# A change to a kernel

A Trainium2 kernel in raw Bass. Each change is traced through the code before it is run; then its result is given, and at the end why.

## The inputs

From the reference program:

~~~python
kernel_name = 'mk_gps_d2_gnn_r8_052da7'
~~~

The reference program's inputs, by name, type and shape:

~~~text
x: float32 [6250, 256]
src: int32 [200000]
dst: int32 [200000]
edge_type_8: int32 [200000]
L0_gnn_Wp: float32 [256, 256]
L0_gnn_a_src: float32 [1, 8, 32]
L0_gnn_a_trg: float32 [1, 8, 32]
L0_gnn_Wskip: float32 [256, 256]
L0_gnn_bias: float32 [256]
L0_mix_Wq: float32 [256, 256]
L0_mix_Wk: float32 [256, 256]
L0_mix_Wv: float32 [256, 256]
L0_mix_Wm: float32 [256, 256]
L0_mix_W1: float32 [512, 512]
L0_mix_W2: float32 [512, 256]
L0_mix_g1: float32 [256]
L0_mix_b1: float32 [256]
L0_mix_g2: float32 [256]
L0_mix_b2: float32 [256]
L0_ffn_W_fx: float32 [256, 512]
L0_ffn_b_fx: float32 [512]
L0_ffn_W_x: float32 [256, 512]
L0_ffn_b_x: float32 [512]
L0_ffn_W_slice: float32 [64, 64]
L0_ffn_b_slice: float32 [64]
L0_ffn_W_q: float32 [64, 64]
L0_ffn_W_k: float32 [64, 64]
L0_ffn_W_v: float32 [64, 64]
L0_ffn_W_out: float32 [512, 256]
L0_ffn_b_out: float32 [256]
L0_ffn_temperature: float32 [1, 8, 1, 1]
L1_gnn_weight: float32 [8, 256, 256]
L1_gnn_bias: float32 [256]
L1_mix_Wqkv: float32 [768, 256]
L1_mix_bqkv: float32 [768]
L1_mix_Wproj: float32 [256, 256]
L1_mix_bproj: float32 [256]
L1_mix_temperature: float32 [1, 8, 1, 1]
L1_ffn_gate_w: float32 [256, 8]
L1_ffn_gate_b: float32 [8]
L1_ffn_W1: float32 [8, 256, 512]
L1_ffn_b1: float32 [8, 512]
L1_ffn_W2: float32 [8, 512, 256]
L1_ffn_b2: float32 [8, 256]
~~~

## The kernel

This version passes the check below. Parts that the changes do not touch are left out, as marked.

~~~python
import struct
from contextlib import ExitStack
import concourse.bass as bass
from concourse import mybir
ALU = mybir.AluOpType
ACT = mybir.ActivationFunctionType
AX = mybir.AxisListType
F32 = mybir.dt.float32
BF16 = mybir.dt.bfloat16
I32 = mybir.dt.int32
I16 = mybir.dt.int16
RMAX = bass.bass_isa.ReduceOp.max
N, C, E = 6250, 256, 200000
P = 125
NT = N // P
H, D = 8, 32
EC = E // P
LANES = 128
# ... lines 19 to 24 left out
LN_EPS = 1e-5
NEG = -1e30
R = 8
# ... lines 28 to 53 left out
    sb = m.sb
    m.ident = sb("ident", [128, 128], F32)
    m.ones = sb("ones", [128, 128], F32)
    m.count_p = sb("count_p", [128, P], F32)
# ... lines 58 to 61 left out
        def _(pool):
            pool.memset(m.ident[:, :], 0.0).then_inc(m.s_const, 1)
            pool.memset(m.ones[:, :], 1.0).then_inc(m.s_const, 1)
            pool.memset(m.ones3[:, :], 1.0)
            pool.iota(m.count_p[:, :], [[1, P]], base=0, channel_multiplier=0,
                      allow_small_or_imprecise_dtypes=True)
            pool.wait_ge(m.s_const, 2)
            pool.affine_select(out=m.ident[:, :], in_=m.ident[:, :], compare_op=ALU.not_equal, fill=1.0,
                               base=0, pattern=[[-1, 128]], channel_multiplier=1)
# ... lines 71 to 83 left out
def row_sums(dve, m, n):
    dve.bn_stats(m.tmp[:, 6 * n:6 * n + 6], m.x[:, n, :])
def row_statistics(nc, m, mean, rstd, tmp, name):
    six = tmp[:, 0:NT * 6].rearrange("p (t s) -> p t s", s=6)
    d = tmp[:, NT * 6:NT * 7]
    v = tmp[:, NT * 7:NT * 8]
    s_var, s_std = m.sem(f"s_var_{name}"), m.sem(f"s_std_{name}")
# ... lines 91 to 105 left out
        def _(act):
            act.wait_ge(s_var, 1)
            act.activation(v, v, ACT.Sqrt).then_inc(s_std, 1)
# ... lines 109 to 111 left out
FS = 2048
# ... lines 113 to 133 left out
        def _(pool):
            pool.iota(p_i[:, :], [[0, 1]], base=0, channel_multiplier=1).then_inc(s_iota, 1)
            pool.iota(m.spare_no[:, :, :], [[0, NT], [128, 2]], base=0, channel_multiplier=1).then_inc(s_iota, 1)
            pool.iota(m.spare_node[:, :, :], [[128, NT], [0, 2]], base=NOBODY, channel_multiplier=0).then_inc(s_iota, 1)
# ... lines 138 to 155 left out
def sorts_and_rows(nc, m, a, row_i, node_f):
    with ExitStack() as ctx:
        sb, ps, sem = m.scope(nc, ctx)
        bits = lambda x: x.bitcast(I32)
        Q = FS // 4
# ... lines 161 to 167 left out
        s_fill, s_node_t, s_src = sem("se_s_fill"), sem("se_s_node_t"), sem("se_s_src")
# ... lines 169 to 172 left out
        p_t, p_a, p_b, p_kv = (ps(f"rowbank{k}", [128, 512]) for k in range(4))
# ... lines 174 to 176 left out
        s_xn, s_tr, s_xt, s_mb, s_ma, s_kmin, s_kexp, s_sc, s_kv, s_mkv, s_act, s_blocks = (sem("pr_" + x) for x in (
            "s_xn", "s_tr", "s_xt", "s_mb", "s_ma", "s_kmin", "s_kexp", "s_sc", "s_kv", "s_mkv", "s_act", "s_blocks"))
        s_out = [sem(f"pr_s_out{u}") for u in range(2)]
        s_q, s_min, s_exp, s_qf, s_num, s_mn, s_tm, s_mt, s_o, s_var, s_std, s_norm, s_xm, s_tz, s_zt, s_h, s_relu, s_y = (
            sem("mi_" + x) for x in ("s_q", "s_min", "s_exp", "s_qf", "s_num", "s_mn", "s_tm", "s_mt", "s_o", "s_var",
                                     "s_std", "s_norm", "s_xm", "s_tz", "s_zt", "s_h", "s_relu", "s_y"))
# ... lines 183 to 189 left out
        pb = lambda name, shape, dt: prep.enter_context(nc.sbuf_tensor(name, shape, dt))
# ... lines 191 to 198 left out
        spare = pb("spare", [128, NT, 2], I32)
        prep.close()
        early = ExitStack()
        eb = lambda name, shape: early.enter_context(nc.sbuf_tensor(name, shape, F32))
        prod = eb("prod", [128, 2, 2, C])
        xn = [eb(f"xn{u}", [P, C]) for u in range(2)]
        row = [eb(f"row{u}", [P, TW]) for u in range(2)]
# ... lines 206 to 226 left out
        six, ysix = sb("mi_six", [P, 2, 6], F32), sb("mi_ysix", [P, 2, 6], F32)
# ... lines 228 to 247 left out
        with m.block() as block:
            @block.sync
            def _(sp):
                def sort_work():
# ... lines 252 to 267 left out
                    for k in range(2 * COUNTED):
# ... lines 269 to 276 stand in the diff
                        yield
                def row_work():
                    sp.wait_ge(s_zero, 3)
                    sp.dma_start(m.table0[N:N + 1, :], pad_row[:, :]).then_inc(s_pad, 16)
# ... lines 281 to 289 left out
                    for n in range(NT):
# ... lines 291 to 293 left out
                        sp.dma_start(m.table0[n * P:n * P + P, :], row[n % 2][:, :]).then_inc(s_out[n % 2], 16)
# ... lines 295 to 301 left out
                weave(plan, sort=sort_work(), rows=row_work())
# ... lines 303 to 309 stand in the diff
                    dve.memset(pick[:, :, :], 0.0)
# ... lines 311 to 883 left out
        self.at = -1
# ... lines 885 to 909 left out
            def _(sp):
                all_of(sp, self.parts["sync"])
            @block.scalar
            def _(act):
                all_of(act, self.parts["scalar"])
            @block.vector
            def _(dve):
                all_of(dve, self.parts["vector"])
            @block.tensor
            def _(pe):
                all_of(pe, self.parts["tensor"])
# ... lines 921 to 932 left out
        sb, ps, sem = m.scope(nc, ctx)
# ... lines 934 to 967 left out
            def _(pool):
                pool.wait_ge(s_top, 1)
                pool.partition_all_reduce(top[:, :], top[:, :], P, RMAX).then_inc(s_all, 1)
# ... lines 971 to 977 left out
        sb, ps, sem = m.scope(nc, ctx)
# ... lines 979 to 985 left out
        diff = sb("at_diff", [128, G, H], F32)
# ... lines 987 to 1164 left out
        sb, ps, sem = m.scope(nc, ctx)
# ... lines 1166 to 1179 left out
            def _(pool):
                pool.wait_ge(s_top, 1)
                pool.partition_all_reduce(top[:, :], top[:, :], 128, RMAX).then_inc(s_all, 1)
            @block.scalar
            def _(act):
                act.wait_ge(s_gap, 1)
                act.activation(z[:, :, :], z[:, :, :], ACT.Exp, scale=-1.0).then_inc(s_exp, 1)
def attention_add(nc, m, a, acc, z):
    with ExitStack() as ctx:
        sb, ps, sem = m.scope(nc, ctx)
# ... lines 1190 to 1196 left out
            def _(sp):
                for n in range(NT):
                    if n >= 4:
                        sp.wait_ge(s_sum, n - 3)
                    sp.dma_start(skip[n % 4][:, :], m.skip_rows[n * P:n * P + P, :]).then_inc(s_skip[n % 4], 16)
            @block.scalar
            def _(act):
                for n in range(NT):
                    act.wait_ge(s_low, n + 1)
                    act.activation(low[n % 2][:, :], low[n % 2][:, :], ACT.Exp).then_inc(s_exp, 1)
# ... lines 1207 to 1235 left out
        sb, ps, sem = m.scope(nc, ctx)
# ... lines 1237 to 1246 left out
        p_t = [ps(f"sw_p_t{k}", [128, 512]) for k in range(2)]
        p_w = [ps(f"sw_p_w{k}", [128, 512]) for k in range(2)]
        p_b = ps("sw_p_b", [128, 512])
        s_zero, s_w, s_t, s_xt, s_p = (sem("sw_" + x) for x in ("s_zero", "s_w", "s_t", "s_xt", "s_p"))
        with m.block() as block:
            @block.sync
            def _(sp):
                sp.dma_start(w_x[:, :, :], a["L0_ffn_W_x"].rearrange("(c p) n -> p c n", p=128)).then_inc(s_w, 16)
                sp.dma_start(b_x1[:, :], a["L0_ffn_b_x"].rearrange("(o p) -> p o", p=128), allow_slow_non_contiguous=True).then_inc(s_w, 16)
                sp.dma_start(b_s[:, :], a["L0_ffn_b_slice"].rearrange("(o p) -> o p", o=1).broadcast_to((3, SL))).then_inc(s_w, 16)
                sp.dma_start(temp[:, :], a["L0_ffn_temperature"].rearrange("a h b c -> a (h b c)").broadcast_to((128, H))).then_inc(s_w, 16)
                sp.wait_ge(s_zero, 1)
                for k in range(2):
                    sp.dma_start(two[64 * k:64 * k + 64, 64 * k:64 * k + 64], a["L0_ffn_W_slice"]).then_inc(s_w, 16)
# ... lines 1261 to 1299 left out
def slice_weights(nc, m, w_log, b_log, swt, sx):
    with ExitStack() as ctx:
        sb, ps, sem = m.scope(nc, ctx)
        xn = [sb(f"sl_xn{u}", [P, C + 1], F32) for u in range(3)]
        xt = [sb(f"sl_xt{u}", [128, 2, P], F32) for u in range(2)]
# ... lines 1305 to 1309 left out
        p_t, p_w = ps("sl_p_t", [128, 512]), ps("sl_p_w", [128, 512])
        s_xn, s_tr, s_xt, s_log, s_sub, s_exp, s_sw, s_wt, s_swt, s_sum = (sem("sl_" + x) for x in (
# ... lines 1312 to 1318 stand in the diff
                def norm(n):
                    if n >= 3:
                        act.wait_ge(s_sum, n - 2)
                    act.activation(xn[n % 3][:, 0:C], m.x[:, n, :], ACT.Identity, scale=m.rstd[:, n:n + 1],
                                   bias=m.nmr[:, n:n + 1]).then_inc(s_xn, 1)
                def copy_xt(n):
                    act.wait_ge(s_tr, n + 1)
                    if n >= 2:
                        act.wait_ge(s_log, n - 1)
                    act.copy(xt[n % 2][:, :, :].rearrange("p c n -> p (c n)"), p_t[:, 0:2 * P]).then_inc(s_xt, 1)
# ... lines 1329 to 1379 left out
                def logits(n):
                    pe.wait_ge(s_xt, n + 1)
                    if n >= 2:
                        pe.wait_ge(s_sub, n - 1)
                    for c in range(2):
                        pe.matmul(p_l[n % 2][0:P, :], xt[n % 2][:, c, :], w_log[:, c, :], start=c == 0, stop=False)
                    pe.matmul(p_l[n % 2][0:P, :], m.ones3[:, 0:P], b_log[:, :], start=False, stop=True).then_inc(s_log, 1)
# ... lines 1387 to 1406 left out
        sb, ps, sem = m.scope(nc, ctx)
# ... lines 1408 to 1417 left out
        b_fx, norm = v[0:1, :], kt[0:1, :]
# ... lines 1419 to 1424 left out
            def _(sp):
                sp.dma_start(w_fx[:, :, :], a["L0_ffn_W_fx"].rearrange("(c p) n -> p c n", p=128)).then_inc(s_w, 16)
                sp.dma_start(b_fx[:, :], a["L0_ffn_b_fx"].rearrange("(o n) -> o n", o=1)).then_inc(s_w, 16)
                for k, w in enumerate((a["L0_ffn_W_q"], a["L0_ffn_W_k"], a["L0_ffn_W_v"])):
                    sp.dma_start(w_qkv[:, k, :], w).then_inc(s_w, 16)
                sp.wait_ge(s_pe, 2)
                sp.dma_start(w_out[:, :, :], a["L0_ffn_W_out"].rearrange("(h c) n -> c h n", c=64)).then_inc(s_w_out, 16)
# ... lines 1432 to 1522 left out
            def _(act):
                act.wait_ge(s_exp, 1)
                act.activation(att[:, :], att[:, :], ACT.Exp, scale=DS ** -0.5).then_inc(s_exp, 1)
def slice_add(nc, m, a, swt, w_back, table_w):
    with ExitStack() as ctx:
        sb, ps, sem = m.scope(nc, ctx)
        bias = sb("so_bias", [P, C], F32)
# ... lines 1530 to 1533 left out
            def _(sp):
                sp.dma_start(bias[:, :], a["L0_ffn_b_out"].rearrange("(o c) -> o c", o=1).broadcast_to((P, C))).then_inc(s_b, 16)
                for c in range(2):
                    sp.dma_start(table_w[:, c, :, :], a["L1_gnn_weight"][:, 128 * c:128 * c + 128, :].rearrange("r p o -> p r o")).then_inc(m.s_table_w, 16)
            @block.tensor
            def _(pe):
                for n in range(NT):
                    if n >= 4:
                        pe.wait_ge(s_x, n - 3)
                    for o in range(4):
                        mm = pe.matmul(p_o[n % 4][0:P, 0:C], swt[:, n, o, :], w_back[:, o, :], start=o == 0, stop=o == 3)
                    mm.then_inc(s_o, 1)
# ... lines 1546 to 1568 left out
def relation_table(nc, m, w, row_i, node_f):
    with ExitStack() as ctx:
        sb, ps, sem = m.scope(nc, ctx)
        bits = lambda x: x.bitcast(I32)
        Q = FS // 4
        xn = [sb(f"rt_xn{u}", [P, C], F32) for u in range(2)]
        xt = [sb(f"rt_xt{u}", [128, 2, P], F32) for u in range(2)]
        row = [sb(f"rt_row{u}", [P, R, C], F32) for u in range(2)]
        keys = [sb(f"rt_keys{u}", [128, FS], F32) for u in range(2)]
        turned = sb("rt_turned", [128, FS], F32)
        p_t = [ps(f"rt_p_t{u}", [128, 512]) for u in range(2)]
        p_w = [ps(f"rt_p_w{k}", [128, 512]) for k in range(4)]
        p_k = [ps(f"rt_p_k{k}", [128, 512]) for k in range(2)]
        s_xn, s_tr, s_xt, s_mm, s_bank = (sem("rt_" + x) for x in (
            "s_xn", "s_tr", "s_xt", "s_mm", "s_bank"))
# ... lines 1584 to 1588 left out
            def _(sp):
                sp.dma_start(keys[0][:, :], m.src_keys).then_inc(s_keys, 16)
                for n in range(NT):
                    sp.wait_ge(s_bank, 4 * n + 4)
                    sp.dma_start(m.table1.rearrange("(n r) c -> n r c", r=R)[n * P:n * P + P, :, :],
                                 row[n % 2][:, :, :]).then_inc(s_out[n % 2], 16)
                for u in range(2):
                    sp.wait_ge(s_out[u], NT // 2 * 16)
            @block.scalar
            def _(act):
                def norm(n):
                    if n >= 2:
                        act.wait_ge(s_tr, n - 1)
                    act.activation(xn[n % 2][:, :], m.x[:, n, :], ACT.Identity, scale=m.rstd[:, n:n + 1],
                                   bias=m.nmr[:, n:n + 1]).then_inc(s_xn, 1)
# ... lines 1604 to 1757 left out
QUAD_AT = 52
NC = H + 1
def relational_plan():
    pairs, early = CH // 2, 11 * (QUAD_AT + 1) // 2
# ... lines 1762 to 1775 left out
def relational_mix(nc, m, a, row_i, node_f, acc):
    with ExitStack() as ctx:
        sb, ps, sem = m.scope(nc, ctx)
# ... lines 1779 to 1781 left out
        s_hot, s_agg, s_acc, s_edge_b = (sem("ag_" + x) for x in ("s_hot", "s_agg", "s_acc", "s_edge_b"))
# ... lines 1783 to 1786 left out
        xn = sb("mo_xn", [P, C], F32)
        xt = sb("mo_xt", [128, 2, P], F32)
        sq = xn
        root = [sb(f"mo_root{u}", [P, H], F32) for u in range(2)]
# ... lines 1791 to 1795 left out
        m_far = sb("m_far", [128, 2, 2, HALF], F32)
# ... lines 1797 to 1803 stand in the diff
        b_term = prod[1][0:3, 4, :, :].rearrange("p s i -> p (s i)").bitcast(BF16)
# ... lines 1805 to 1811 left out
        p_t, p_k, p_v, p_q = p_f[:, 0:2 * P], p_f[0:P, 0:C], p_f[0:P, C:2 * C], p_f[0:P, C:2 * C]
# ... lines 1813 to 1816 left out
        p_y = p_n[2:4]
# ... lines 1818 to 1820 left out
        s_xn, s_tr, s_xt, s_kv, s_sq, s_sum, s_root, s_v, s_k, s_prod, s_fold = (sem("mo_" + x) for x in (
            "s_xn", "s_tr", "s_xt", "s_kv", "s_sq", "s_sum", "s_root", "s_v", "s_k", "s_prod", "s_fold"))
        r_xn, r_tr, r_xt, r_q, r_sq, r_sum, r_root, r_qn, r_prod, r_turn, r_part, r_mul, r_y, r_yn, r_ty, r_yt, r_o, r_x = (
            sem("qa_" + x) for x in ("s_xn", "s_tr", "s_xt", "s_q", "s_sq", "s_sum", "s_root", "s_qn", "s_prod", "s_turn",
                                     "s_part", "s_mul", "s_y", "s_yn", "s_ty", "s_yt", "s_o", "s_x"))
        plan, bank, free = relational_plan()
        with nc.Block() as block:
            @block.gpsimd
            def _(pool):
                for i in range(CH // 2):
                    if i >= RING:
                        pool.wait_ge(s_agg, i - RING + 1)
                    for j in range(2):
                        pool.indirect_dma_start(out=rows[:, i % RING, j, :], out_offset=None, in_=m.table1,
                                                in_offset=bass.IndirectOffsetOnAxis(ap=row_i[:, 2 * i + j:2 * i + j + 1], axis=0)
# ... lines 1836 to 1842 stand in the diff
                    sp.dma_start(b_in[:, lo:lo + wide.shape[1]], wide.broadcast_to((3, wide.shape[1]))).then_inc(s_w, 16)
# ... lines 1844 to 1912 left out
            def _(dve):
# ... lines 1914 to 1936 left out
                def row_work():
                    for f in MIX_FRAMES:
                        k, i, q = f + 1, f - QUAD_AT + 1, f - QUAD_AT + 2
                        e = f - QUAD_AT - 1
                        for t in range(SLOTS):
# ... lines 1942 to 2013 left out
                            if 0 <= q < NT and t == 16:
                                dve.wait_ge(r_sq, q + 1)
                                dve.tensor_reduce(root[0][:, :], heads(sq[:, :]), AX.X, ALU.add).then_inc(r_sum, 1)
                            yield
                def one_hot(n):
                    dve.tensor_tensor(hot[n % 2][:, :, :], m.count_p[:, :].unsqueeze(1).broadcast_to((128, HOTS, P)),
                                      node_f[:, n * HOTS:n * HOTS + HOTS].unsqueeze(2).broadcast_to((128, HOTS, P)),
                                      ALU.is_equal).then_inc(s_hot, 1)
                def edge_work():
                    for i in range(CH // 2):
                        for j in range(2):
                            n, g = divmod(2 * i + j, G)
                            if g == 0:
                                tiles = ahead if n > 0 else tiles_of(nc, mybir.EngineType.DVE, m.tile_src, 0)
# ... lines 2028 to 2034 stand in the diff
# ... lines 2035 to 2041 left out
# ... lines 2042 to 2048 stand in the diff
# ... lines 2049 to 2051 left out
            def _(pe):
# ... lines 2053 to 2189 left out
                pe.wait_ge(s_zero, 1)
# ... lines 2191 to 2218 stand in the diff
        w2 = sb("ex_w2", [128, NE, 4, C], F32)
# ... lines 2220 to 2226 stand in the diff
        hid = [space[:, HID_AT + 2 * u:HID_AT + 2 * u + 2, :].rearrange("p h c -> p (h c)") for u in range(2)]
        back = space[:, BACK_AT:BACK_AT + 2 * RING_G, :].rearrange("p (r k) c -> p r k c", k=2)
        xt = [sb(f"ex_xt{u}", [128, 2, 2 * P], F32) for u in range(2)]
        prob = sb("ex_prob", [P, NT, NE], F32)
# ... lines 2231 to 2244 stand in the diff
        place = sb("ex_place", [128, 2, NT], I32)
# ... lines 2246 to 2267 stand in the diff
        pairs = NT // 2
        def experts_of(engine, g):
            return nc.values_load_multi_w_load_instructions(
                chunk_e[0:1, MG * g:MG * g + MG], engines=[engine], min_val=0, max_val=NE - 1,
                skip_runtime_bounds_check_because="the number of an expert is a count from 0, made at most NE - 1")[1]
        with m.block() as block:
            @block.sync
            def _(sp):
                sp.dma_start(w_g[:, :, :], a["L1_ffn_gate_w"].rearrange("(c p) e -> p c e", p=128)).then_inc(s_g, 16)
                sp.dma_start(b_g[:, :], a["L1_ffn_gate_b"].rearrange("(o e) -> o e", o=1).broadcast_to((P, NE))).then_inc(s_g, 16)
# ... lines 2278 to 2280 left out
                    sp.dma_start(w2[:, :, k, :], a["L1_ffn_W2"][:, 128 * k:128 * k + 128, :].rearrange("e p n -> p e n")).then_inc(s_w, 16)
# ... lines 2282 to 2292 stand in the diff
                        sp.dma_start(m.moe_out[LANES * k:LANES * k + LANES, :], ys[:, k % RY, :]).then_inc(s_st[k % RY], 16)
# ... lines 2294 to 2299 left out
            def _(act):
# ... lines 2301 to 2317 stand in the diff
                        if c >= 1:
                            act.wait_ge(s_y, c)
                        act.copy(ht[(c + 1) % 2].rearrange("p q n -> p (q n)"), p_u[(c + 1) % 2][:, :]).then_inc(s_ht, 1)
# ... lines 2321 to 2324 left out
            def _(pool):
                pool.affine_select(out=before[:, :, :], in_=m.ones[0:P, 0:NE * NE].rearrange("p (e j) -> p e j", e=NE),
                                   compare_op=ALU.is_gt, fill=0.0, base=0, pattern=[[1, NE], [-1, NE]],
# ... lines 2328 to 2340 stand in the diff
                    r = n % RING_G
# ... lines 2342 to 2348 left out
            def _(dve):
# ... lines 2350 to 2358 left out
                def ranks(g):
# ... lines 2360 to 2372 left out
                    dve.tensor_tensor(same[:, :, :, :], same[:, :, :, :],
                                      before[:, :, :].unsqueeze(1).broadcast_to((P, GT, NE, NE)), ALU.mult)
                    dve.drain()
# ... lines 2376 to 2415 stand in the diff
                for s, k in enumerate((1, 2, 4)):
                    dve.tensor_tensor(num[(s + 1) % 2][:, k:NE], num[s % 2][:, k:NE], num[s % 2][:, 0:NE - k], ALU.add)
# ... lines 2418 to 2441 stand in the diff
                dve.drain()
# ... lines 2443 to 2446 left out
                def copy_turned(c):
                    dve.wait_ge(s_tc, c + 1)
                    if c >= 2:
                        dve.wait_ge(s_h, c - 1)
                    dve.tensor_copy(xtc[c % 2][:, :, :].rearrange("p c n -> p (c n)"), p_t[c % 2][:, 0:2 * LANES]).then_inc(s_xtc, 1)
# ... lines 2452 to 2482 left out
            def _(pe):
                pe.wait_ge(s_g, 32)
                def gate(i):
                    pe.wait_ge(s_xt, i + 1)
# ... lines 2487 to 2489 left out
                    for j in range(2):
                        at = NE * (2 * (i % 5) + j)
                        for c in range(2):
# ... lines 2493 to 2498 stand in the diff
                        pe.wait_ge(s_xt, i - 1)
                    for c in range(2):
                        for j in range(2):
# ... lines 2502 to 2514 stand in the diff
                        pe.wait_ge(s_xtc, c - 1)
# ... lines 2516 to 2535 left out
                def back_to_rows(c, e):
# ... lines 2537 to 2539 left out
                    for q in range(4):
                        mm = pe.matmul(p_y[c % 2][:, 0:C], ht[c % 2][:, q, :],
# ... lines 2542 to 2548 stand in the diff
                        k = c + 2
                        if k % MG == 0:
# ... lines 2551 to 2558 left out
def program(nc, a, out):
    with ExitStack() as ctx:
        m = Shared()
        m.sb = lambda name, shape, dt: ctx.enter_context(nc.sbuf_tensor(name, shape, dt))
        m.sem = lambda name: ctx.enter_context(nc.semaphore(name))
        m.block = nc.Block
# ... lines 2565 to 2578 left out
        def scope(nc, inner):
            return (lambda name, shape, dt: inner.enter_context(nc.sbuf_tensor(name, shape, dt)),
                    lambda name, shape: inner.enter_context(nc.psum_tensor(name, shape, F32)),
                    phase_semaphore)
        m.scope = scope
        m.table0 = nc.dram_tensor("table0", (N + 1, TW), F32).ap()
# ... lines 2585 to 2591 stand in the diff
        m.mean = m.sb("mean", [P, NT], F32)
        m.rstd = m.sb("rstd", [P, NT], F32)
        m.nmr = m.sb("nmr", [P, NT], F32)
        m.tmp = m.sb("tmp", [P, NT * 8], F32)
# ... lines 2596 to 2598 left out
        early = lambda name, shape, dt: sorted_edges.enter_context(nc.sbuf_tensor(name, shape, dt))
# ... lines 2600 to 2619 left out
        with ExitStack() as relational:
# ... lines 2621 to 2625 left out
            with ExitStack() as tables:
                table_w = tables.enter_context(nc.sbuf_tensor("table_w", [128, 2, R, C], F32))
                with ExitStack() as slices:
# ... lines 2629 to 2643 left out
                    shift_of(nc, m, m.mean, m.rstd, m.nmr)
                relation_table(nc, m, table_w, row_src, node_src)
# ... lines 2646 to 2657 stand in the diff
        def _(dve):
            dve.scalar_tensor_tensor(out=nmr[:, :], in0=mean[:, :], scalar=-1.0, in1=rstd[:, :],
                                     op0=ALU.mult, op1=ALU.mult)
# ... lines 2661 to 2684 left out
~~~

## The check

Each version is built for the chip and then run in the instruction-level simulator with its race detector on. The run must end, and the outputs must be finite and agree with the reference within bounds. A version can fail by a data race, a semaphore race, a deadlock, NaN or inf, wrong values, a read of memory that it has not written, or a refusal by the build. The simulator fills memory that was never written with NaN and refuses most reads of bytes that still belong to an earlier tile.

## Change 1, to the kernel above

~~~diff
--- before.py
+++ after.py
@@ -269,8 +269,6 @@
                         yield
                     sp.wait_ge(s_src, 1)
                     sp.dma_start(m.src_keys, keys[0][:, :]).then_inc(s_kept, 16)
-                    sp.dma_start(m.moe_in[0:MC * LANES, :].rearrange("(p a) (h c) -> p (a h) c", p=LANES, h=2),
-                                 m.ones[:, :].unsqueeze(1).broadcast_to((128, 2 * MC, 128))).then_inc(s_fill, 16)
                     sp.dma_start(m.moe_out[MC * LANES:, :].rearrange("(p a) (h c) -> p (a h) c", p=LANES, h=2),
                                  m.ones[:, :].unsqueeze(1).broadcast_to((128, 6, 128))).then_inc(s_fill, 16)
                     for k in range(SORTED):
@@ -303,7 +301,7 @@
                 sp.wait_ge(s_node_t, 1)
                 sp.dma_start(m.node_t.rearrange("(p e) -> p e", p=128), keys[0][:, FS // 2:FS].bitcast(BF16)).then_inc(s_fill, 16)
                 sp.wait_ge(s_kept, 16)
-                sp.wait_ge(s_fill, 48)
+                sp.wait_ge(s_fill, 32)
             @block.vector
             def _(dve):
                 def sort_work():
@@ -1312,7 +1310,14 @@
             "s_xn", "s_tr", "s_xt", "s_log", "s_sub", "s_exp", "s_sw", "s_wt", "s_swt", "s_sum"))
         zero = sb("sl_zero", [128, C + 1], F32)
         s_zero = sem("sl_s_zero")
+        s_fill = sem("sl_s_fill")
         with m.block() as block:
+            @block.sync
+            def _(sp):
+                for e in range(NE):
+                    sp.dma_start(m.moe_in[CAP * e:CAP * e + CAP, :].rearrange("(p a) (h c) -> p (a h) c", p=LANES, h=2),
+                                 m.ones[:, :].unsqueeze(1).broadcast_to((128, 2 * CAP // LANES, 128))).then_inc(s_fill, 16)
+                sp.wait_ge(s_fill, 16 * NE)
             @block.scalar
             def _(act):
                 act.wait_ge(s_zero, 1)
@@ -1797,7 +1802,8 @@
         v_sum = sb("v_sum", [3, 2, HALF], BF16)
         part = [sb(f"qa_part{k}", [128, 4, P], F32) for k in range(2)]
         z = sb("qa_z", [P, H], F32)
-        y = sb("qa_y", [P, C], F32)
+        y_all = sb("qa_y", [128, C], F32)
+        y = y_all[0:P, :]
         yt = sb("qa_yt", [128, 2, P], F32)
         zero = prod[0][:, 0, :, :].rearrange("p s i -> p (s i)")
         b_in, b_rest = (prod[1][0:3, k:k + 2, :, :].rearrange("p h s i -> p (h s i)") for k in (0, 2))
@@ -1836,7 +1842,7 @@
                                                 ).then_inc(s_gath[i % RING], 16)
             @block.sync
             def _(sp):
-                sp.dma_start(y[:, :], a["L1_gnn_bias"].rearrange("(o c) -> o c", o=1).broadcast_to((P, C))).then_inc(s_edge_b, 16)
+                sp.dma_start(y_all[:, :], a["L1_gnn_bias"].rearrange("(o c) -> o c", o=1).broadcast_to((128, C))).then_inc(s_edge_b, 16)
                 sp.dma_start(w[:, :, :], a["L1_mix_Wqkv"][:, C:3 * C].rearrange("(c p) n -> p c n", p=128)).then_inc(s_w, 16)
                 for lo, bias in ((0, a["L1_mix_bqkv"][C:3 * C]), (2 * C, a["L1_mix_bqkv"][0:C]), (3 * C, a["L1_mix_bproj"])):
                     wide = bias.rearrange("(o n) -> o n", o=1)
@@ -2028,7 +2034,7 @@
                             if 2 * i + j > 0:
                                 dve.wait_ge(s_acc, 2 * i + j)
                             dve.wait_ge(s_agg, i + 1)
-                            row = acc[:, bass.ds(tiles[g], 1), :].rearrange("p o w -> p (o w)")
+                            row = acc[0:P, bass.ds(tiles[g], 1), :].rearrange("p o w -> p (o w)")
                             dve.tensor_tensor(row, row, p_edge[bank[i]][0:P, C * j:C * j + C], ALU.add).then_inc(s_acc, 1)
                             if g == G - 2 and n + 1 < NG:
                                 ahead = tiles_of(nc, mybir.EngineType.DVE, m.tile_src, n + 1)
@@ -2042,7 +2048,7 @@
                 dve.drain().then_inc(s_zero, 1)
                 one_hot(0)
                 dve.wait_ge(s_edge_b, 16)
-                dve.tensor_copy(acc[:, :, :], y[:, :].unsqueeze(1).broadcast_to((P, NT, C)))
+                dve.tensor_copy(acc[:, :, :], y_all[:, :].unsqueeze(1).broadcast_to((128, NT, C)))
                 dve.wait_ge(s_w, 80)
                 dve.tensor_scalar(temp[:, :], temp[:, :], Q_SCALE ** 2, None, ALU.mult)
                 three_terms(dve, m, b_in, b_rest, b_term, b3[:, :])
@@ -2191,28 +2197,18 @@
                 for p_z in p_n + p_m[1:]:
                     pe.matmul(p_z[:, :], zero[:, 0:128], zero, start=True, stop=False, skip_group_check=True)
                 weave(plan, edges=edge_work(), rows=row_work())
-def relational_add(nc, m, acc):
-    with m.block() as block:
-        @block.vector
-        def _(dve):
-            for n in range(NT + 1):
-                if n < NT:
-                    dve.scalar_tensor_tensor(out=m.x[:, n, :], in0=acc[:, n, :], scalar=0.0, in1=m.x[:, n, :],
-                                             op0=ALU.max, op1=ALU.add)
-                if n >= 1:
-                    row_sums(dve, m, n - 1)
-                dve.drain()
 FH = 512
 NE = 8
 GT = 10
 MC = (2 * N + NE * (LANES - 1)) // LANES
 MG = 15
+CAP = -(-N // LANES) * LANES
 RX, RY, LA = 8, 6, 5
 BIAS_AT = RX + RY
 HID_AT = BIAS_AT + 2 * NE
 BACK_AT = HID_AT + 4
 RING_G = (NT - BACK_AT) // 2
-def experts(nc, m, a, out):
+def experts(nc, m, a, space, spare, spare_half, out):
     with ExitStack() as ctx:
         sb, ps, sem = m.scope(nc, ctx)
         w1 = sb("ex_w1", [128, 2, NE, FH], F32)
@@ -2220,7 +2216,6 @@
         b2 = sb("ex_b2", [128, NE, C], F32)
         w_g = sb("ex_w_g", [128, 2, NE], F32)
         b_g = sb("ex_b_g", [P, NE], F32)
-        space = sb("ex_space", [128, NT, C], F32)
         xn = space[0:P, :, :]
         xs, ys = space[:, 0:RX, :], space[:, RX:RX + RY, :]
         b1 = space[:, BIAS_AT:HID_AT, :].rearrange("p (e h) c -> p e (h c)", h=2)
@@ -2231,14 +2226,19 @@
         rank = sb("ex_rank", [P, NT, NE], F32)
         col = sb("ex_col", [P, NT], F32)
         over = sb("ex_over", [P, GT, NE, NE], F32)
-        same = sb("ex_same", [P, GT, NE, NE], F32)
+        same = spare_half[0:P, 0:2 * GT * NE * NE].bitcast(F32).rearrange("p (t e j) -> p t e j", t=GT, e=NE)
         before = sb("ex_before", [P, NE, NE], F32)
         tri_f = sb("ex_tri_f", [P, P], F32)
         tri = sb("ex_tri", [P, P], BF16)
         full = sb("ex_full", [P, P], BF16)
         sel = sb("ex_sel", [P, NT, NE], BF16)
         run = [sb(f"ex_run{u}", [P, NT, NE], F32) for u in range(2)]
-        pos = sb("ex_pos", [P, NT, NE], F32)
+        sel_sum = sb("ex_sel_sum", [P, NE], BF16)
+        sel_part = sb("ex_sel_part", [P, NE], F32)
+        region_i = sb("ex_region_i", [P, NE], I32)
+        region = sb("ex_region", [P, NE], F32)
+        place_f = sb("ex_place_f", [P, 2, NT], F32)
+        place_in = sb("ex_place_in", [128, 2, NT], I32)
         num = [sb(f"ex_num{u}", [P, NE], F32) for u in range(2)]
         num_i = sb("ex_num_i", [P, NE], I32)
         base = sb("ex_base", [P, NE], F32)
@@ -2246,22 +2246,29 @@
         cw = sb("ex_cw", [P, 2, NT], F32)
         chunk_f = sb("ex_chunk_f", [1, MC], F32)
         chunk_e = sb("ex_chunk_e", [1, MC], I16)
-        xtc = [sb(f"ex_xtc{u}", [128, 2, LANES], F32) for u in range(2)]
-        ht_both = sb("ex_ht", [128, 2, 4, LANES], F32)
+        chunk_at = sb("ex_chunk_at", [1, MC], I32)
+        xtc = [spare[:, 8 * LANES + 2 * LANES * u:8 * LANES + 2 * LANES * u + 2 * LANES].bitcast(F32)
+               .rearrange("p (c n) -> p c n", c=2) for u in range(2)]
+        ht_both = spare[:, 0:8 * LANES].bitcast(F32).rearrange("p (u q n) -> p u q n", u=2, q=4)
         ht = [ht_both[:, u, :, :] for u in range(2)]
         chunk_ge = ht_both[0:1, :, :, :].rearrange("p u q n -> p (u q n)")[:, 0:MC * NE].rearrange("p (c e) -> p c e", e=NE)
         p_t = [ps(f"ex_p_t{k}", [128, 512]) for k in range(2)]
         p_g = [ps(f"ex_p_g{k}", [128, 512]) for k in range(2)]
         p_h = [ps(f"ex_p_h{k}", [128, 512]) for k in range(2)]
         p_y = [ps(f"ex_p_y{k}", [128, 512]) for k in range(2)]
-        p_pre, p_tot = p_h
+        p_pos = [p[0:P, 0:GT * NE].rearrange("p (t e) -> p t e", e=NE) for p in p_h]
+        p_tot = p_y[0]
         p_u = p_g
         s_g, s_w, s_tri, s_xn, s_tr, s_xt, s_gate, s_logit, s_sub, s_exp, s_sel, s_pre, s_place, s_scat = (
             sem("ex_" + x) for x in ("s_g", "s_w", "s_tri", "s_xn", "s_tr", "s_xt", "s_gate", "s_logit", "s_sub", "s_exp",
                                      "s_sel", "s_pre", "s_place", "s_scat"))
         s_b1, s_tc, s_xtc, s_h, s_hid, s_gelu, s_u, s_ht, s_y, s_ys, s_fin, s_out = (sem("ex_" + x) for x in (
             "s_b1", "s_tc", "s_xtc", "s_h", "s_hid", "s_gelu", "s_u", "s_ht", "s_y", "s_ys", "s_fin", "s_out"))
-        s_clear = sem("ex_s_clear")
+        s_var, s_std, s_norm, s_pos, s_in, s_tot = (sem("ex_" + x) for x in ("s_var", "s_std", "s_norm", "s_pos", "s_in", "s_tot"))
+        six = m.tmp[:, 0:NT * 6].rearrange("p (t s) -> p t s", s=6)
+        part_of = lambda x, g: x[:, GT * g:GT * g + GT]
+        diff, var = m.tmp[:, NT * 6:NT * 7], m.tmp[:, NT * 7:NT * 8]
+        groups, half = NT // GT, GT // 2
         s_xs = [sem(f"ex_s_xs{r}") for r in range(RX)]
         s_st = [sem(f"ex_s_st{r}") for r in range(RY)]
         s_back = [sem(f"ex_s_back{r}") for r in range(RING_G)]
@@ -2282,11 +2289,17 @@
                 sp.dma_start(b2[:, :, :], a["L1_ffn_b2"].rearrange("(o e) c -> o e c", o=1).broadcast_to((128, NE, C))).then_inc(s_w, 16)
                 sp.wait_ge(s_scat, 32 * NT)
                 sp.dma_start(b1, a["L1_ffn_b1"].rearrange("(o e) n -> o e n", o=1).broadcast_to((128, NE, FH))).then_inc(s_b1, 16)
+                sp.wait_ge(s_place, 1)
+                starts = {}
                 for c in range(MC + LA):
                     if c < MC:
+                        if c % MG == 0:
+                            starts = nc.values_load_multi_w_load_instructions(
+                                chunk_at[0:1, c:c + MG], engines=[mybir.EngineType.SP], min_val=0, max_val=NE * CAP - LANES,
+                                skip_runtime_bounds_check_because="made at most the last chunk of the last region")[1]
                         if c >= RX:
                             sp.wait_ge(s_tc, c - RX + 1)
-                        sp.dma_start(xs[:, c % RX, :], m.moe_in[LANES * c:LANES * c + LANES, :]).then_inc(s_xs[c % RX], 16)
+                        sp.dma_start(xs[:, c % RX, :], m.moe_in[bass.ds(starts[c % MG], LANES), :]).then_inc(s_xs[c % RX], 16)
                     if c >= LA:
                         k = c - LA
                         sp.wait_ge(s_ys, k + 1)
@@ -2301,17 +2314,28 @@
                 def exps(g):
                     act.wait_ge(s_sub, g + 1)
                     act.activation(prob[:, GT * g:GT * g + GT, :], prob[:, GT * g:GT * g + GT, :], ACT.Exp).then_inc(s_exp, 1)
-                for i in range(pairs):
-                    for j in range(2):
-                        n = 2 * i + j
-                        if n % GT == 0:
-                            act.wait_ge(s_clear, n // GT + 1)
-                        ins = act.activation(xn[:, n, :], m.x[:, n, :], ACT.Identity, scale=m.rstd[:, n:n + 1],
-                                             bias=m.nmr[:, n:n + 1])
-                    ins.then_inc(s_xn, 1)
-                    if i >= 7 and (i - 7) % 5 == 0:
-                        exps((i - 7) // 5)
-                exps(NT // GT - 1)
+                def root(g):
+                    act.wait_ge(s_var, g + 1)
+                    act.activation(part_of(var, g), part_of(var, g), ACT.Sqrt).then_inc(s_std, 1)
+                def copy_turned(i):
+                    act.wait_ge(s_tr, i + 1)
+                    if i >= 2:
+                        act.wait_ge(s_gate, i - 1)
+                    act.copy(xt[i % 2][:, :, :].rearrange("p c n -> p (c n)"), p_t[i % 2][:, 0:4 * P]).then_inc(s_xt, 1)
+                root(0)
+                for g in range(groups):
+                    act.wait_ge(s_norm, g + 1)
+                    for i in range(half * g, half * g + half):
+                        for n in (2 * i, 2 * i + 1):
+                            ins = act.activation(xn[:, n, :], m.x[:, n, :], ACT.Identity, scale=m.rstd[:, n:n + 1],
+                                                 bias=m.nmr[:, n:n + 1])
+                        ins.then_inc(s_xn, 1)
+                        if i > half * g:
+                            copy_turned(i - 1)
+                    copy_turned(half * g + half - 1)
+                    if g + 1 < groups:
+                        root(g + 1)
+                    exps(g)
                 for c in range(-2, MC - 1):
                     if c + 1 >= 0:
                         act.wait_ge(s_u, c + 2)
@@ -2328,13 +2352,17 @@
                                    channel_multiplier=0).then_inc(s_tri, 1)
                 pool.affine_select(out=tri_f[:, :], in_=m.ones[0:P, 0:P], compare_op=ALU.is_gt, fill=0.0, base=0,
                                    pattern=[[1, P]], channel_multiplier=-1).then_inc(s_tri, 1)
-                pool.iota(place[:, :, :], [[3 * NT, 2], [3, NT]], base=MC * LANES - P, channel_multiplier=1).then_inc(s_tri, 1)
-                pool.wait_ge(s_xn, pairs)
-                pool.wait_ge(s_place, 1)
+                pool.iota(place[:, :, :], [[0, 2], [0, NT]], base=MC * LANES - P, channel_multiplier=1).then_inc(s_tri, 1)
+                pool.iota(place_in[:, :, :], [[3 * NT, 2], [3, NT]], base=NE * CAP - P, channel_multiplier=1).then_inc(s_tri, 1)
+                pool.iota(region_i[:, :], [[CAP, NE]], base=0, channel_multiplier=0).then_inc(s_tri, 1)
                 for n in range(NT):
+                    if n % GT == 0:
+                        pool.wait_ge(s_xn, half * (n // GT + 1))
+                        pool.wait_ge(s_in, n // GT + 1)
                     for k in range(2):
-                        pool.indirect_dma_start(out=m.moe_in, out_offset=bass.IndirectOffsetOnAxis(ap=place[:, k, n:n + 1], axis=0),
+                        pool.indirect_dma_start(out=m.moe_in, out_offset=bass.IndirectOffsetOnAxis(ap=place_in[:, k, n:n + 1], axis=0),
                                                 in_=space[:, n, :], in_offset=None).then_inc(s_scat, 16)
+                pool.wait_ge(s_place, 2)
                 for r in range(RY):
                     pool.wait_ge(s_st[r], 16 * ((MC - 1 - r) // RY + 1))
                 for n in range(NT):
@@ -2376,40 +2404,69 @@
                     dve.tensor_tensor(over[:, :, :, :], over[:, :, :, :], same[:, :, :, :], ALU.add)
                     dve.drain()
                     dve.tensor_reduce(rank[:, GT * g:GT * g + GT, :], over[:, :, :, :], AX.X, ALU.add)
-                for g in range(NT // GT):
-                    dve.memset(space[96:128, GT * g:GT * g + GT, :], 0.0).then_inc(s_clear, 1)
-                dve.wait_ge(s_tri, 3)
-                dve.wait_ge(s_g, 32)
+                def add(g):
+                    for n in range(GT * g, GT * g + GT + 1):
+                        if n < GT * g + GT:
+                            dve.scalar_tensor_tensor(out=m.x[:, n, :], in0=space[0:P, n, :], scalar=0.0, in1=m.x[:, n, :],
+                                                     op0=ALU.max, op1=ALU.add)
+                        if n > GT * g:
+                            row_sums(dve, m, n - 1)
+                        dve.drain()
+                    s, mean, d, v = six[:, GT * g:GT * g + GT, :], part_of(m.mean, g), part_of(diff, g), part_of(var, g)
+                    dve.tensor_tensor(mean, s[:, :, 1], s[:, :, 4], ALU.add)
+                    dve.tensor_tensor(d, s[:, :, 1], s[:, :, 4], ALU.subtract)
+                    dve.tensor_tensor(v, s[:, :, 2], s[:, :, 5], ALU.add)
+                    dve.drain()
+                    dve.tensor_scalar(mean, mean, 0.5, None, ALU.mult)
+                    dve.scalar_tensor_tensor(out=d, in0=d, scalar=0.25, in1=d, op0=ALU.mult, op1=ALU.mult)
+                    dve.tensor_scalar(v, v, 1.0 / C, LN_EPS, ALU.mult, ALU.add)
+                    dve.drain()
+                    dve.tensor_tensor(v, v, d, ALU.add).then_inc(s_var, 1)
+                def norm(g):
+                    dve.wait_ge(s_std, g + 1)
+                    dve.reciprocal(part_of(m.rstd, g), part_of(var, g))
+                    dve.drain()
+                    dve.scalar_tensor_tensor(out=part_of(m.nmr, g), in0=part_of(m.mean, g), scalar=-1.0, in1=part_of(m.rstd, g),
+                                             op0=ALU.mult, op1=ALU.mult).then_inc(s_norm, 1)
+                def choose(g):
+                    ranks(g)
+                    dve.drain()
+                    chosen = sel[:, GT * g:GT * g + GT, :]
+                    dve.tensor_scalar(chosen, rank[:, GT * g:GT * g + GT, :], 2.0, None, ALU.is_lt).then_inc(s_sel, 1)
+                    dve.drain()
+                    dve.tensor_reduce(sel_part[:, :], chosen.rearrange("p t e -> p e t"), AX.X, ALU.add)
+                    dve.wait_ge(s_pos, g + 1)
+                    at = run[0][:, 0:GT, :]
+                    dve.tensor_tensor(at, p_pos[g % 2], region[:, :].unsqueeze(1).broadcast_to((P, GT, NE)), ALU.add)
+                    dve.tensor_tensor(sel_sum[:, :], sel_sum[:, :], sel_part[:, :], ALU.add).then_inc(s_tot, 1)
+                    dve.drain()
+                    for k in range(2):
+                        dve.scalar_tensor_tensor(out=run[1][:, GT * k:GT * k + GT, :], in0=rank[:, GT * g:GT * g + GT, :],
+                                                 scalar=float(k), in1=at, op0=ALU.is_equal, op1=ALU.mult)
+                    dve.drain()
+                    here = place_f[:, :, GT * g:GT * g + GT]
+                    dve.tensor_reduce(here, run[1][:, 0:2 * GT, :].rearrange("p (k t) e -> p k t e", k=2), AX.X, ALU.add)
+                    dve.drain()
+                    dve.tensor_copy(place_in[0:P, :, GT * g:GT * g + GT], here).then_inc(s_in, 1)
+                add(0)
+                dve.wait_ge(s_tri, 5)
                 dve.tensor_copy(tri[:, :], tri_f[:, :])
                 dve.memset(full[:, :], 1.0)
-                for i in range(pairs):
-                    dve.wait_ge(s_tr, i + 1)
-                    if i >= 2:
-                        dve.wait_ge(s_gate, i - 1)
-                    dve.tensor_copy(xt[i % 2][:, :, :].rearrange("p c n -> p (c n)"), p_t[i % 2][:, 0:4 * P]).then_inc(s_xt, 1)
-                    if i >= 5 and i % 5 == 0:
-                        logits(i // 5 - 1)
-                    if i >= 7 and (i - 7) % 5 == 0:
-                        ranks((i - 7) // 5)
-                logits(NT // GT - 1)
-                ranks(NT // GT - 1)
-                dve.drain()
-                dve.tensor_scalar(sel[:, :, :], rank[:, :, :], 2.0, None, ALU.is_lt).then_inc(s_sel, 1)
+                dve.memset(sel_sum[:, :], 0.0)
+                dve.tensor_copy(region[:, :], region_i[:, :])
+                norm(0)
+                dve.wait_ge(s_g, 32)
+                for g in range(groups):
+                    if g + 1 < groups:
+                        add(g + 1)
+                    logits(g)
+                    if g + 1 < groups:
+                        norm(g + 1)
+                    choose(g)
                 dve.wait_ge(s_pre, 1)
-                tot = p_tot[0:P, 0:NT * NE].rearrange("p (t e) -> p t e", e=NE)
-                dve.tensor_copy(run[0][:, :, :], tot)
-                dve.drain()
-                at, k = 0, 1
-                while k < NT:
-                    dve.tensor_tensor(run[1 - at][:, k:NT, :], run[at][:, k:NT, :], run[at][:, 0:NT - k, :], ALU.add)
-                    dve.tensor_copy(run[1 - at][:, 0:k, :], run[at][:, 0:k, :])
-                    dve.drain()
-                    at, k = 1 - at, 2 * k
-                dve.tensor_scalar(num_i[:, :], run[at][:, NT - 1, :], float(LANES - 1), None, ALU.add)
-                dve.tensor_tensor(pos[:, :, :], run[at][:, :, :], tot, ALU.subtract)
+                dve.tensor_scalar(num_i[:, :], p_tot[0:P, 0:NE], float(LANES - 1), None, ALU.add)
                 dve.drain()
                 dve.tensor_scalar(num_i[:, :], num_i[:, :], 7, None, ALU.logical_shift_right)
-                dve.tensor_tensor(pos[:, :, :], pos[:, :, :], p_pre[0:P, 0:NT * NE].rearrange("p (t e) -> p t e", e=NE), ALU.add)
                 dve.drain()
                 dve.tensor_copy(num[0][:, :], num_i[:, :])
                 dve.drain()
@@ -2418,24 +2475,36 @@
                     dve.tensor_copy(num[(s + 1) % 2][:, 0:k], num[s % 2][:, 0:k])
                     dve.drain()
                 dve.tensor_tensor(base[:, :], num[1][:, :], num_i[:, :], ALU.subtract)
+                dve.tensor_scalar(num[0][:, :], num_i[:, :], -float(LANES), float(CAP), ALU.mult, ALU.add)
+                last = NE - 1
+                ge = chunk_ge[:, :, 0:last]
+                dve.tensor_tensor(ge, m.count_p[0:1, 0:MC].unsqueeze(2).broadcast_to((1, MC, last)),
+                                  num[1][0:1, 0:last].unsqueeze(1).broadcast_to((1, MC, last)), ALU.is_ge)
                 dve.drain()
-                dve.scalar_tensor_tensor(out=pos[:, :, :], in0=base[:, :].unsqueeze(1).broadcast_to((P, NT, NE)),
-                                         scalar=float(LANES), in1=pos[:, :, :], op0=ALU.mult, op1=ALU.add)
+                dve.tensor_reduce(chunk_f[:, :], ge, AX.X, ALU.add)
+                dve.drain()
+                dve.tensor_copy(chunk_e[:, :], chunk_f[:, :])
+                dve.tensor_tensor(ge, ge, num[0][0:1, 0:last].unsqueeze(1).broadcast_to((1, MC, last)), ALU.mult)
+                dve.drain()
+                dve.tensor_reduce(chunk_f[:, :], ge, AX.X, ALU.add)
+                dve.drain()
+                dve.scalar_tensor_tensor(out=chunk_f[:, :], in0=m.count_p[0:1, 0:MC], scalar=float(LANES), in1=chunk_f[:, :],
+                                         op0=ALU.mult, op1=ALU.add)
+                dve.drain()
+                dve.tensor_scalar(chunk_at[:, :], chunk_f[:, :], float(NE * CAP - LANES), None, ALU.min)
+                dve.drain().then_inc(s_place, 1)
+                dve.scalar_tensor_tensor(out=base[:, :], in0=base[:, :], scalar=float(LANES), in1=region[:, :],
+                                         op0=ALU.mult, op1=ALU.subtract)
                 dve.drain()
                 for k in range(2):
-                    dve.scalar_tensor_tensor(out=run[k][:, :, :], in0=rank[:, :, :], scalar=float(k), in1=pos[:, :, :],
-                                             op0=ALU.is_equal, op1=ALU.mult)
+                    dve.scalar_tensor_tensor(out=run[k][:, :, :], in0=rank[:, :, :], scalar=float(k),
+                                             in1=base[:, :].unsqueeze(1).broadcast_to((P, NT, NE)), op0=ALU.is_equal, op1=ALU.mult)
                 dve.drain()
                 for k in range(2):
                     dve.tensor_reduce(cw[:, k, :], run[k][:, :, :], AX.X, ALU.add)
                 dve.drain()
-                dve.tensor_copy(place[0:P, :, :], cw[:, :, :]).then_inc(s_place, 1)
-                dve.tensor_tensor(chunk_ge[:, :, :], m.count_p[0:1, 0:MC].unsqueeze(2).broadcast_to((1, MC, NE)),
-                                  num[1][0:1, :].unsqueeze(1).broadcast_to((1, MC, NE)), ALU.is_ge)
-                dve.drain()
-                dve.tensor_reduce(chunk_f[:, :], chunk_ge[:, :, :], AX.X, ALU.add)
-                dve.drain()
-                dve.tensor_scalar(chunk_e[:, :], chunk_f[:, :], float(NE - 1), None, ALU.min).then_inc(s_place, 1)
+                dve.tensor_tensor(place[0:P, :, :], cw[:, :, :], place_f[:, :, :], ALU.add)
+                dve.drain().then_inc(s_place, 1)
                 for k in range(2):
                     dve.scalar_tensor_tensor(out=run[k][:, :, :], in0=rank[:, :, :], scalar=float(k), in1=prob[:, :, :],
                                              op0=ALU.is_equal, op1=ALU.mult)
@@ -2493,6 +2562,21 @@
                             mm = pe.matmul(p_g[g % 2][0:P, at:at + NE], xt[i % 2][:, c, P * j:P * j + P], w_g[:, c, :],
                                            start=c == 0, stop=c == 1)
                     mm.then_inc(s_gate, 1)
+                def positions(g):
+                    pe.wait_ge(s_sel, g + 1)
+                    if g >= 1:
+                        pe.wait_ge(s_tot, g)
+                    if g >= 2:
+                        pe.wait_ge(s_in, g - 1)
+                    p, chosen = p_pos[g % 2], sel[:, GT * g:GT * g + GT, :]
+                    mm = pe.matmul(p, tri[:, :], chosen, start=True, stop=False, skip_group_check=True)
+                    if g >= 1:
+                        mm = pe.matmul(p, full[:, :], sel_sum[:, :].unsqueeze(1).broadcast_to((P, GT, NE)), start=False,
+                                       stop=False, skip_group_check=True)
+                    for t in range(GT - 1):
+                        mm = pe.matmul(p[:, t + 1:GT, :], full[:, :], chosen[:, t:t + 1, :].broadcast_to((P, GT - 1 - t, NE)),
+                                       start=False, stop=t == GT - 2, skip_group_check=True)
+                    mm.then_inc(s_pos, 1)
                 for i in range(pairs):
                     pe.wait_ge(s_xn, i + 1)
                     if i >= 2:
@@ -2502,13 +2586,15 @@
                             at = (2 * c + j) * P
                             mm = pe.transpose(p_t[i % 2][:, at:at + P], xn[:, 2 * i + j, 128 * c:128 * c + 128], m.ident[0:P, 0:P])
                     mm.then_inc(s_tr, 1)
-                    if i >= 1:
+                    if i >= 1 and i % half > 0:
                         gate(i - 1)
-                gate(pairs - 1)
-                pe.wait_ge(s_sel, 1)
-                flat = sel[:, :, :].rearrange("p t e -> p (t e)")
-                pe.matmul(p_pre[0:P, 0:NT * NE], tri[:, :], flat, start=True, stop=True)
-                pe.matmul(p_tot[0:P, 0:NT * NE], full[:, :], flat, start=True, stop=True).then_inc(s_pre, 1)
+                    if i % half == half - 1:
+                        gate(i)
+                    if i >= half and i % half == 2:
+                        positions(i // half - 1)
+                positions(groups - 1)
+                pe.wait_ge(s_tot, groups)
+                pe.matmul(p_tot[0:P, 0:NE], full[:, :], sel_sum[:, :], start=True, stop=True).then_inc(s_pre, 1)
                 def turn(c):
                     pe.wait_ge(s_xs[c % RX], 16 * (c // RX + 1))
                     if c >= 2:
@@ -2542,7 +2628,7 @@
                                        w2[:, bass.ds(e, 1), q, :].rearrange("p o n -> p (o n)"), start=q == 0, stop=q == 3)
                     mm.then_inc(s_y, 1)
                 pe.wait_ge(s_w, 112)
-                pe.wait_ge(s_place, 2)
+                pe.wait_ge(s_place, 1)
                 lists = {}
                 for c in range(-3, MC):
                     if 0 <= c + 2 < MC:
@@ -2585,7 +2671,7 @@
         m.skip_rows = nc.dram_tensor("skip_rows", (N, C), F32).ap()
         m.table1 = nc.dram_tensor("table1", (R * N, C), F32).ap()
         m.node_t = nc.dram_tensor("node_t", (FS * LANES,), BF16).ap()
-        m.moe_in = nc.dram_tensor("moe_in", ((MC + 3) * LANES, C), F32).ap()
+        m.moe_in = nc.dram_tensor("moe_in", (NE * CAP + 3 * LANES, C), F32).ap()
         m.moe_out = nc.dram_tensor("moe_out", ((MC + 3) * LANES, C), F32).ap()
         constants(nc, m)
         m.x = m.sb("x", [P, NT, C], F32)
@@ -2646,12 +2732,9 @@
             t.run(nc, m)
             m.block = nc.Block
             clear_semaphores()
-            acc = hold("acc1", [P, NT, C], F32)
+            acc = hold("acc1", [128, NT, C], F32)
             relational_mix(nc, m, a, row_src, node_src, acc)
-            relational_add(nc, m, acc)
-        row_statistics(nc, m, m.mean, m.rstd, m.tmp, "moe")
-        shift_of(nc, m, m.mean, m.rstd, m.nmr)
-        experts(nc, m, a, out)
+            experts(nc, m, a, acc, row_src, node_src, out)
 def shift_of(nc, m, mean, rstd, nmr):
     with m.block() as block:
         @block.vector
~~~

### Trace

1. The diff, in order.
 - `sorts_and_rows`: drops the `moe_in` fill; the `s_fill` wait goes from 48 to 32.
 - `slice_weights`: a sync part with eight `moe_in` fills on the new `sl_s_fill`.
 - `relational_mix`: `y_all` has 128 partitions; `acc` is copied on 128 and updated on `0:P`.
 - `relational_add`, the MoE `row_statistics` and `shift_of` go; their work moves into `experts` as `add`, `root`, `norm`.
 - `experts` buffers: `space` is `acc`; `xtc`, `ht_both`, `same` alias `row_src` and `node_src`; new are `sel_sum`, `sel_part`, `region_i`, `region`, `place_f`, `place_in`, `chunk_at`; `p_pos` uses the `p_h` banks, `p_tot` the first `p_y` bank.
 - SP: chunk loads at dynamic rows. ACT: roots, norms, turned copies, exps. Pool: scatters by group. DVE: `choose(g)` and a new tail. PE: `positions(g)`.
 - `moe_in` grows; `acc1` has 128 partitions; `experts` runs inside `relational`.

2. Fill counts. The old three fills gave 48; two remain, giving 32. CAP = 49*128 = 6272. Each new fill sees p=128, a=49, h=2, so (128, 98, 128), equal to `2 * CAP // LANES` = 98. Eight fills give 128 = `16 * NE`, the wait used. The Trainium skill warns about intermediate values when DMAs share a semaphore; this wait takes the full total, so it holds.

3. Row indices. For partitions 125 to 127, `place_in` is `NE*CAP - 125 + p + 150k + 3n`: first NE*CAP, last NE*CAP + 299, inside the extra 384 rows and never repeated. These partitions of `space` hold the bias, written by `dve.tensor_copy(acc[:, :, :], y_all...)`. `place` gives MC*128 to MC*128+2 there, MC = 105, inside the filled `moe_out` tail. No unwritten read appears.

4. Chunk table. `chunk_e` counts the first seven experts with c at or past their inclusive chunk sum, so its maximum is 7. `chunk_at` = 128c + sum(CAP - 128*n_e) over those experts, the row of the chunk in its region, capped at NE*CAP - 128. An expert has at most 6250 rows, below 6272. `c:c+MG` runs 0:15 to 90:105. Closed.

5. Aliases. `ht_both` takes columns 0:1024 and `xtc` 1024:1536 of `row_src`, which needs at least 1563 chunk columns for 200000 edges. `same` takes 1280 half-words, 640 floats = 10*8*8. Their last readers are in the block before. The dtype and width declarations are left out.

6. Space. Removed: 51200 + 2048 + 4096 + 2560 + 1600. Added: acc1 51200 kept, both spares kept (about 9.4 to 12.3 KB), `tile_src` kept (about 3.2 KB), about 1.3 KB of small tensors. The net growth is roughly 3.6 to 6.5 KB. Shared buffers in left-out lines keep the total from being formed, so no refusal is shown.

7. Does the group pipeline deadlock? groups = 5, half = 5. DVE: `add(0)`, `norm(0)`, then `add(1)`, `logits(0)`, `norm(1)`, `choose(0)`. ACT: `root(0)`, xn for pairs 0 to 4 with copies, `root(1)`, `exps(0)`. `gate(4)` is issued at i=4, so `logits(0)` does not depend on pair 5. `positions(0)` comes at i=7: s_xn 8 needs s_norm 2, incremented before `choose(0)`. It waits s_sel 1, which `choose(0)` gives before its own s_pos wait. A middle trip g=2 has `positions(2)` at i=17 with s_tot 2 and s_in 1, both met. `positions(4)` follows the loop with s_sel 5, s_tot 4, s_in 3. No cycle.

8. PSUM. `positions(g)` starts with `start=True` on `tri`, then accumulates over the same 80 columns, with subsets `t+1:GT`. The Trainium skill, on PSUM accumulation, says the first matmul clears the bits of its bank and later ones add where they are set, which gives the exclusive prefix. Reuse at g=2 waits s_in 1, after the DVE read of bank 0. `p_tot` is read before `s_place` 1, which PE awaits before chunk work. No conflict.

9. `space` handover. ACT writes `xn[:, n, :]` after s_norm g+1, which follows the DVE reads of `add(g)`. SP overwrites slots after s_scat 1600; the last scatters needed s_in 5, hence s_pos 5, which PE raises after all its transposes. Ordered. `s_tri` counts to 5: two selects and three iotas.

10. DVE same-engine dependences in `add` and `norm`. x[n] is written, drained, then read by `row_sums` on the next trip. mean, d and v are drained between stages; v goes to ACT through s_var and returns through s_std; rstd is drained before nmr. Clean.

11. `choose(g)`. `tensor_scalar(chosen...)` increments s_sel, then a drain. Next comes `dve.tensor_reduce(sel_part[:, :], ...)` with no increment, `dve.wait_ge(s_pos, g + 1)`, `tensor_tensor(at, ...)`, and `tensor_tensor(sel_sum[:, :], sel_sum[:, :], sel_part[:, :], ALU.add)`. What orders the write of `sel_part` before this read? s_pos comes from PE, which waited on s_sel g+1, raised before the reduce was issued. For g=0, s_sel=1 can start PE and s_pos=1 can return with the reduce still unfinished. The next `drain` stands after the sum. Nothing signals completion of the reduce.

12. Does the intervening `at` operation close it? The VectorE page says a same-engine read after write is not safe without a semaphore, though one intervening operation removed the stale read in its measurement. That is timing on silicon, not an ordering edge. The surrounding code drains at every other such dependence, even in `add`, where other operations lie between write and read. A detector that counts only drains and semaphores reports the pair at g=0 and on each later trip.

13. The DVE tail. `num_i`, `num`, `base`, `ge`, `chunk_f`, `chunk_at`, `run` and, where it goes into `place`, `cw` each have a drain between write and read; `s_place` is raised on drains. `place_f` is drained several times before its final read. Nothing further found.

14. Weighing. Counts, indices, banks and waits close. The open place is `sel_part`: written by the reduce and read by the `sel_sum` addition with neither drain nor covering semaphore. It is met on the first group whatever the data. Values would probably still be right, so the forecast is a report from the race detector; the remaining doubt is whether it accepts the intervening operation.

Verdict before the run: it fails with a data race (chance of passing: 30 in 100).

### Result

The version failed with a data race.

~~~text
RaceCondition: Single-core race (core 0)
READ(ex_sel_part) without proper synchronization with prior op WRITE(ex_sel_part) which is DVE instruction #11112, but this READ is only synchronized with DVE instructions through #11111.
Prior Instruction I-105379 : DVE TensorReduce out=[dt.float32@ex_sel_part_set:[[8, 125], [1, 8]]] in=[dt.bfloat16@ex_sel_set:[[400, 125], [1, 8], [8, 10]]] op=AluOpType.add axis=AxisListType.X 
Current Instruction I-105382 : DVE TensorTensor out=[dt.bfloat16@ex_sel_sum_set:[[8, 125], [1, 8]]] in=[dt.bfloat16@ex_sel_sum_set:[[8, 125], [1, 8]], dt.float32@ex_sel_part_set:[[8, 125], [1, 8]]] op=AluOpType.add  update:S[ex_s_tot]++1
~~~

## Trying a fix

Step 11 found this fault. DVE instruction #11112 is the `TensorReduce` into `ex_sel_part`; the reading `TensorTensor` I-105382, which updates `ex_s_tot`, is synchronized only through #11111. The repair needs a completed reduce, so a drain goes directly after it, as `choose` does elsewhere.

~~~diff
--- before.py
+++ after.py
@@ -2436,4 +2436,5 @@
                     dve.drain()
                     dve.tensor_reduce(sel_part[:, :], chosen.rearrange("p t e -> p e t"), AX.X, ALU.add)
+                    dve.drain()
                     dve.wait_ge(s_pos, g + 1)
                     at = run[0][:, 0:GT, :]
~~~

The new drain completes the reduce before the `sel_sum` addition on all five groups. It changes no semaphore count and takes no memory, and it stands before the `s_pos` wait, after `s_sel` has already been raised, so it cannot form a cycle. The remaining printed dependences of `choose` and the tail have drains. The doubt is a second fault in the tail or in left-out lines that the first report hid. Chance of passing: 84 in 100.

The patched version passed the check.

The run confirms that ordering the reduce removes the report, and that the rest of change 1 passes this check with its inputs; the patched version was not run on a chip. The patch cures the fault and keeps all of the change. It gives up the freedom of the `at` addition to start before the reduce completes. A drain between `at` and the `sel_sum` addition would also cover the reduce.

## Why change 1 failed

The VectorE page of the Trainium skill says that the pipeline flush after each operation does not make a same-engine read after write safe, and that AWS's compiler treats such a pair as needing a semaphore. The check asks for a drain or a semaphore that covers the write, and here neither covers the reduce. Before the change there was no `sel_part`: PE formed the totals from the whole of `sel`, and DVE summed them with a drain in each round.

Harm on a chip is unclear. The page measured that one intervening operation removed the stale read, and `at` is such an operation, but that is no guarantee.

The trace in hindsight. Step 11 decided it and holds, and step 12 rightly separated the measured effect of an intervening operation from an ordering edge. Step 5 rested on left-out declarations, and step 6 partly on guessed widths of the spare buffers. The result settles the doubt in step 14: the race detector does not accept the intervening operation. The patched version passes, so no fault in the aliases, the space, the pipeline of groups or the row indices shows in this check.

To carry over. When a later DVE operation reads what an earlier DVE operation wrote, check for a drain or semaphore that covers the write itself. A wait on another engine counts only if that engine's signal chain starts at the completion of the write or after it, not at an instruction before it.
